# A change to a kernel

A Trainium2 kernel in raw Bass. Each change is traced through the code before it is run; then its result is given, and at the end why.

## The kernel

This version passes the check below. Parts that the changes do not touch are left out, as marked.

~~~python
from contextlib import ExitStack
import concourse.bass as bass
from concourse import mybir
F32 = mybir.dt.float32
BF16 = mybir.dt.bfloat16
I32 = mybir.dt.int32
I16 = mybir.dt.int16
U32 = mybir.dt.uint32
ALU = mybir.AluOpType
ACT = mybir.ActivationFunctionType
AX = mybir.AxisListType
P = 128
NODES, DIM = 2500, 256
HEADS, HEAD = 4, 64
EDGES = 80000
TILES = -(-NODES // P)
PAD = TILES * P
LAST = NODES - (TILES - 1) * P
GROUPS = EDGES // P
SPAN = 32
PASSES = -(-NODES // SPAN)
SUBS = GROUPS + PASSES
G = 4
QUADS = SUBS // G
RUN = 8
SUBS_RUN = RUN * G
# ... lines 27 to 29 left out
CHUNKS = -(-SUBS // P)
# ... lines 31 to 34 left out
HCOLS = HEAD + 1
ACC = HEADS * HCOLS
PEN = P + 1
ROWS = PEN + 2 * P
# ... lines 39 to 41 left out
EXPERTS, FF = 8, 1024
CAP = -(-5 * NODES // (4 * EXPERTS))
FCH = FF // P
# ... lines 45 to 50 stand in the diff
    eng.sem_inc(m.met, 1)
class Chain:
    def __init__(self, eng, sem, base):
        self.eng, self.sem, self.base, self.n = eng, sem, base, 0
    def step(self, ins, settled=None):
        self.n += 1
        ins.then_inc(self.sem, 1)
        self.eng.wait_ge(self.sem, self.base + self.n)
        if settled:
            settle(self.eng, settled)
def over_tiles(eng, body, count=TILES):
# ... lines 62 to 66 left out
def skewed(eng, turn):
    turn(0, 0, None, None)
    for n in range(1, 4):
        turn(n, n % 2, n - 1, (n - 1) % 2)
    with eng.Fori(2, TILES // 2) as it:
# ... lines 72 to 87 stand in the diff
    return not isinstance(n, int) or n >= 2
def sem_set(nc, ctx, prefix, names):
    sems = {}
    for name in names.split():
        if name[-1] == "*":
            sems[name[:-1]] = [semaphore(nc, ctx, f"{prefix}_{name[:-1]}{i}") for i in range(2)]
        else:
            sems[name] = semaphore(nc, ctx, f"{prefix}_{name}")
    return sems
def semaphore(nc, ctx, name):
    if isinstance(ctx, list):
        ctx.append(nc.alloc_semaphore(name=name))
        return ctx[-1]
    return ctx.enter_context(nc.semaphore(name))
# ... lines 102 to 105 left out
def memory(nc, ctx):
    m = Memory()
    def sb(name, shape, dt=F32):
        return ctx.enter_context(nc.sbuf_tensor(name, shape, dt))
    def dram(name, shape, dt=F32):
        return nc.dram_tensor(name, shape, dt, kind="Internal").ap()
    m.ident = sb("ident", [P, P])
    m.ones = sb("ones", [P, P])
    m.tri = sb("tri", [P, P])
    m.tile_ids = sb("tile_ids", [P, TILES, 2])
    m.expert_row = sb("expert_row", [P, EXPERTS])
    m.x = sb("x_rows", [P, TILES, DIM])
    m.xn = sb("xn_rows", [P, TILES, DIM + 1])
    m.xnt = sb("xnt_rows", [P, TILES, DIM])
    m.att_relu = sb("att_relu", [P, DIM])
# ... lines 121 to 128 stand in the diff
    m.idx = sb("src_cols", [P, SUBS_PAD], I32)
    m.cyclic = sb("cyclic_cols", [P, SUBS_PAD], BF16)
    m.links = sb("links", [1, 4, SUBS_PAD], BF16)
    m.keep = sb("keep_cols", [P, QUADS])
    m.final = sb("final_rows", [P, TILES], I32)
    m.bank = [ctx.enter_context(nc.psum_tensor(f"bank{i}", [P, 512], F32)) for i in range(8)]
    m.bias = sb("gat_bias", [P, DIM])
# ... lines 136 to 140 left out
    m.prepared = ctx.enter_context(nc.semaphore("prepared"))
    m.weights_in = [ctx.enter_context(nc.semaphore(f"weights_in{q}")) for q in range(2)]
    m.met = ctx.enter_context(nc.semaphore("met"))
    m.d_xl = dram("d_xl", (PAD, ROW))
    m.d_xr = dram("d_xr", (PAD, ROW3), BF16)
# ... lines 146 to 153 stand in the diff
        return ctx.enter_context(nc.sbuf_tensor(name, shape, dt))
    m.w_lr = sb("w_lr", [P, 2, 2, ROW])
    m.w_q = sb("w_q", [P, 2, DIM])
    m.w_k = sb("w_k", [P, 2, DIM])
    m.w_v = sb("w_v", [P, 2, DIM])
# ... lines 159 to 165 stand in the diff
    m.w1 = sb("w1_rows", [P, 2, 2, FF])
    m.w2 = sb("w2_rows", [P, 2, FCH, DIM])
    m.b1 = sb("b1_cols", [P, 2, FCH])
    m.b2 = sb("b2_cols", [P, 2, 2])
def prepare(nc, ctx, m, a):
    sb = lambda name, shape, dt=F32: ctx.enter_context(nc.sbuf_tensor(name, shape, dt))
    s = sem_set(nc, m.front, "pre", "weights att ids ident ones chain scaled fill")
    lane = sb("p_lane", [P, P], I32)
    ids = sb("p_ids", [P, TILES, 2], I32)
# ... lines 175 to 178 left out
    with nc.Block() as block:
        @block.sync
        def _(sp):
            full = TILES - 1
            sp.dma_start(m.x[:, 0:full, :], a.x[0:full * P, :].rearrange("(t p) c -> p t c", p=P)).then_inc(s["fill"], 16)
            sp.dma_start(att_raw[:, :], a.att.rearrange("h c -> (h c)").partition_broadcast(P)).then_inc(s["att"], 16)
            for half in range(2):
                rows = slice(half * P, half * P + P)
                sp.dma_start(m.w_lr[:, half, 0, 0:DIM], a.W_l[rows, :]).then_inc(s["weights"], 16)
                sp.dma_start(m.w_lr[:, half, 1, 0:DIM], a.W_r[rows, :]).then_inc(s["weights"], 16)
                sp.dma_start(m.w_q[:, half, :], a.W_qk[0, rows, :]).then_inc(s["weights"], 16)
                sp.dma_start(m.w_k[:, half, :], a.W_qk[1, rows, :]).then_inc(s["weights"], 16)
# ... lines 191 to 208 stand in the diff
            pool.iota(ids[:, :, 0], [[P, TILES]], base=0, channel_multiplier=1).then_inc(s["ids"], 1)
            pool.iota(ids[:, :, 1], [[P, TILES]], base=0, channel_multiplier=0).then_inc(s["ids"], 1)
            pool.iota(eids[:, :], [[1, EXPERTS]], base=0, channel_multiplier=0).then_inc(s["ids"], 1)
            pool.wait_ge(s["ones"], 4)
            pool.affine_select(out=m.ident[:, :], in_=m.ident[:, :], compare_op=ALU.not_equal, fill=1.0, base=0,
                               pattern=[[-1, P]], channel_multiplier=1).then_inc(s["ident"], 1)
            pool.affine_select(out=m.tri[:, :], in_=m.ones[:, :], compare_op=ALU.is_ge, fill=0.0, base=0,
                               pattern=[[1, P]], channel_multiplier=-1).then_inc(s["ident"], 1)
        @block.vector
        def _(dve):
            dve.wait_ge(s["ids"], 4)
            dve.tensor_copy(m.lane_up[:, :], lane[:, :]).then_inc(s["scaled"], 1)
            dve.tensor_copy(m.tile_ids[:, :, :], ids[:, :, :]).then_inc(s["scaled"], 1)
            dve.tensor_copy(m.lane[:, :], ids[:, 0:1, 0]).then_inc(s["scaled"], 1)
            dve.wait_ge(s["scaled"], 2)
            dve.tensor_scalar(m.xn[:, :, DIM], m.tile_ids[:, :, 0], float(NODES), None, ALU.is_lt).then_inc(s["scaled"], 1)
            dve.tensor_copy(m.expert_row[:, :], eids[:, :]).then_inc(s["scaled"], 1)
            dve.wait_ge(s["att"], 16)
            dve.tensor_scalar(att_lin[:, :], att_raw[:, :], 0.2, None, ALU.mult).then_inc(s["scaled"], 1)
            dve.tensor_scalar(m.att_relu[:, :], att_raw[:, :], 0.8, None, ALU.mult).then_inc(s["scaled"], 1)
            dve.wait_ge(s["weights"], 160)
            dve.wait_ge(s["scaled"], 6)
            for half in range(2):
                dve.tensor_tensor(wa[:, half, :], m.w_lr[:, half, 0, 0:DIM], att_lin[:, :], ALU.mult).then_inc(s["chain"], 1)
            for half in range(2):
                dve.wait_ge(s["chain"], half + 1)
                dve.tensor_reduce(m.w_lr[:, half, 0, DIM:ROW], wa[:, half, :].rearrange("p (h c) -> p h c", h=HEADS), AX.X, ALU.add)
def plan(nc, ctx, m, a):
    sb = lambda name, shape, dt=F32: ctx.enter_context(nc.sbuf_tensor(name, shape, dt))
# ... lines 238 to 256 left out
    turn = sb("n_turn", [PASSES, G])
# ... lines 258 to 270 left out
    rows = sb("n_rows", [P, CHUNKS, ROWS])
    held = sb("n_held", [P, 2, CHUNKS + 1])
    up = sb("n_up", [P, P])
    up_first = sb("n_up_first", [P, P])
    down = sb("n_down", [P, P])
# ... lines 276 to 291 left out
    half = 512
# ... lines 293 to 302 left out
    with nc.Block() as block:
        @block.sync
        def _(sp):
            sp.dma_start(ends_i[:, :], a.dst.rearrange("(g e) -> g e", e=P)[:, P - 1:P].rearrange("g e -> e g"),
                         allow_slow_non_contiguous=True).then_inc(s["ends"], 16)
            sp.wait_ge(s["tables"], 1)
            sp.dma_start(m.d_rel.rearrange("(c p) e -> p c e", p=P), rel16[:, :, :]).then_inc(s["stored"], 16)
            sp.wait_ge(s["tables"], 2)
            sp.dma_start(m.d_rows.rearrange("(c p) e -> p c e", p=P), rows[:, :, :]).then_inc(s["stored"], 16)
            sp.wait_ge(s["tables"], 3)
            sp.dma_start(m.links[0:1, :, :].rearrange("o k (c p) -> o (k c) p", p=P), links_t[:, :]).then_inc(s["stored"], 16)
            sp.wait_ge(s["stored"], 48)
        @block.gpsimd
        def _(pool):
# ... lines 317 to 334 left out
        def _(dve):
            ch = Chain(dve, s["chain"], 0)
            dve.wait_ge(s["iotas"], 8)
            dve.tensor_copy(number[:, :], number_i[:, :]).then_inc(s["chain"], 1)
            dve.tensor_scalar(limit[:, :], number_i[:, :], float(SPAN), None, ALU.mult).then_inc(s["chain"], 1)
            dve.tensor_scalar(hit[:, :, :], turn_i[:, :, :], 0.0, None, ALU.is_equal).then_inc(s["chain"], 1)
# ... lines 341 to 344 left out
            dve.tensor_scalar(inner[:, :], end_i[:, :], 0.0, None, ALU.not_equal).then_inc(s["chain"], 1)
            dve.tensor_scalar(quadrant[:, :], m.lane[:, :], float(SPAN), None, ALU.is_ge).then_inc(s["chain"], 1)
            dve.wait_ge(s["ends"], 16)
            dve.tensor_copy(ends[:, :], ends_i[:, :]).then_inc(s["chain"], 1)
            dve.wait_ge(s["chain"], 5)
            dve.tensor_reduce(turn[:, :], hit[:, :, :], AX.X, ALU.add).then_inc(s["chain"], 1)
            dve.tensor_reduce(inner1[:, :], inner[:, :], AX.X, ALU.min).then_inc(s["chain"], 1)
            dve.wait_ge(s["chain"], 7)
            dve.tensor_copy(lanes[:, :, :], turn[:, :].unsqueeze(2).to_broadcast([PASSES, G, SPAN])).then_inc(s["chain"], 1)
# ... lines 354 to 369 left out
            dve.tensor_scalar(row_of[:, :], place[:, :], float(GROUPS - 1), None, ALU.min).then_inc(s["places"], 1)
            dve.wait_ge(s["walkps"], 2)
            dve.tensor_scalar(m.base[:, :], ps_base, float(LAST_BASE), None, ALU.min).then_inc(s["chain"], 1)
# ... lines 373 to 375 left out
            dve.tensor_tensor(m.keep[:, 1:QUADS], held_at[:, 1:QUADS], held_at[:, 0:QUADS - 1], ALU.is_equal).then_inc(s["chain"], 1)
# ... lines 377 to 392 left out
            dve.tensor_copy(src[:, :, :], src_i[:, :, :]).then_inc(s["turned"], 1)
# ... lines 394 to 400 left out
            dve.tensor_tensor(cyc[:, :, :], cyc[:, :, :], inside[:, :, :], ALU.mult).then_inc(s["turned"], 1)
# ... lines 402 to 404 left out
            dve.tensor_tensor(single[:, :], dst[:, :, 0], dst[:, :, P - 1], ALU.is_equal).then_inc(s["chain"], 1)
            ch.n += 1
            dve.tensor_tensor(same[:, 0, :], ps_shift[:, 0, :], dst[:, :, 0], ALU.is_equal).then_inc(s["chain"], 1)
# ... lines 408 to 419 left out
            dve.tensor_tensor(links[:, 0, :], single[:, :], join[:, 0:CHUNKS], ALU.mult).then_inc(s["chain"], 1)
            dve.tensor_copy(links[:, 1, :], join[:, 0:CHUNKS]).then_inc(s["chain"], 1)
            dve.tensor_tensor(links[:, 2, :], single[:, :], goes_on[:, :], ALU.mult).then_inc(s["chain"], 1)
            dve.tensor_copy(links[:, 3, :], goes_on[:, :]).then_inc(s["chain"], 1)
# ... lines 424 to 470 left out
    sb = lambda name, shape, dt=F32: ctx.enter_context(nc.sbuf_tensor(name, shape, dt))
    s = sem_set(nc, m.front, "prj", "var rstd xn xn_kept norm_chain split_chain xtps xt kept right left keysps hi xl rest xr max stored_l* stored_r* neg")
    st = sb("a_st", [P, 6])
# ... lines 474 to 499 left out
            def tile(n, q):
                sp.wait_ge(s["xr"], n + 1)
                settle(sp, m)
                sp.dma_start(m.d_xr[bass.ds(n * P, P), :], xr3[:, q, :]).then_inc(s["stored_r"][q], 16)
# ... lines 504 to 508 left out
        def _(pool):
            pool.memset(neghalf[:, :], -0.5).then_inc(s["neg"], 1)
            pool.wait_ge(s["neg"], 1)
            def turn(lead, ql, lag, qg):
                if lead is not None:
                    pool.wait_ge(s["var"], lead + 1)
                    rstd_pool(pool, rs[:, :], ve[:, :], neghalf[:, :]).then_inc(s["rstd"], 1)
            skewed(pool, turn)
# ... lines 517 to 547 left out
            def tile(n, q, more=True):
                if more:
                    layer_norm(n + 2, q)
                if later(n) or n == 1:
                    key_maximum(n - 1, 1 - q)
                split(n, q)
# ... lines 554 to 612 left out
    sb = lambda name, shape, dt=F32: ctx.enter_context(nc.sbuf_tensor(name, shape, dt))
    s = sem_set(nc, m.front, "lam", "top shiftps shift xt keysps e ctxps ctx turnedps turned chain lam var rstd wqps wq bn mixps mix")
    mx = sb("l_mx", [P, 2])
    shift = sb("l_shift", [1, DIM])
# ... lines 617 to 624 left out
    st = sb("l_st", [P, 2, 6])
# ... lines 626 to 633 left out
        def _(sp):
            sp.wait_ge(m.prepared, m.zero_stored)
        @block.scalar
        def _(act):
            def tile(n, q):
                act.wait_ge(s["keysps"], n + 1)
                if later(n):
                    act.wait_ge(s["ctxps"], n - 1)
                act.activation(e[:, q, :], m.bank[q][:, 0:DIM], ACT.Exp).then_inc(s["e"], 1)
            over_tiles(act, tile)
        @block.gpsimd
        def _(pool):
            def tile(n, q):
                if later(n):
                    pool.wait_ge(s["keysps"], n - 1)
                pool.tensor_copy(xnt[:, q, :], m.xnt[:, bass.ds(n, 1), :].rearrange("p t c -> p (t c)")).then_inc(s["xt"], 1)
            over_tiles(pool, tile)
            pool.memset(neghalf[:, :], -0.5).then_inc(s["rstd"], 1)
            pool.wait_ge(s["rstd"], 1)
            pool.wait_ge(s["var"], 1)
            rstd_pool(pool, rs[:, :], ve[:, :], neghalf[:, :]).then_inc(s["rstd"], 1)
# ... lines 655 to 661 left out
            dve.tensor_tensor(shift[:, :], bk_row[:, :], m.bank[5][0:1, 0:DIM], ALU.subtract).then_inc(s["shift"], 1)
# ... lines 663 to 666 left out
                dve.tensor_copy(ctxt[:, half, :], m.bank[2 + half][:, 0:DIM + 1]).then_inc(s["ctx"], 1)
# ... lines 668 to 670 left out
            dve.tensor_copy(acc[:, :, :].rearrange("p h d -> p (h d)"), m.bank[7][:, :]).then_inc(s["turned"], 1)
# ... lines 672 to 686 left out
                dve.tensor_copy(m.w_mix[:, half, :], m.bank[2 + half][:, 0:DIM]).then_inc(s["mix"], 1)
            dve.tensor_copy(m.b_mix[:, :], m.bank[4][0:1, 0:DIM]).then_inc(s["mix"], 1)
# ... lines 689 to 743 left out
        self.turn, self.slot = turn + slot // RING, slot % RING
        self.k = self.turn * RING + self.slot
        self.at = self.slot % RUN
# ... lines 747 to 757 left out
def over_quads(eng, body, behind=0):
    for slot in range(RING):
        body(Quad(0, slot))
    with eng.Fori(1, TURNS - 1) as turn:
        for slot in range(RING):
            body(Quad(turn, slot))
    for slot in range(RING + behind):
        body(Quad(TURNS - 1, slot))
def attend(nc, ctx, m, a):
    sb = lambda name, shape, dt=F32: ctx.enter_context(nc.sbuf_tensor(name, shape, dt))
    s = sem_set(nc, m.sems, "att", "init idx sel edges summed relu score lin turned run top ends heads fwd bwd carried drop cols raised tops topped diff rr f fac ex prod selt agg old acc rows* links fixed")
    loaded = [m.sems.enter_context(nc.semaphore(f"att_loaded{r}")) for r in range(4)]
    stored = [m.sems.enter_context(nc.semaphore(f"att_stored{r}")) for r in range(4)]
# ... lines 771 to 778 left out
    rows = sb("e_rows", [P, 2, ROWS])
# ... lines 780 to 810 left out
        row = m.links[0:1, kind, bass.ds(o.run * SUBS_RUN, SUBS_RUN)]
        return row.unsqueeze(1).to_broadcast([1, HEADS, SUBS_RUN])
    with nc.Block() as block:
# ... lines 814 to 824 left out
            def load_rows(q):
                p = q.slot // RUN
                if q.since(2 * RUN):
                    sp.wait_ge(s["tops"], q.run - 1)
                    settle(sp, m)
                subs = bass.ds(q.run * SUBS_RUN, SUBS_RUN)
                sp.dma_start(rows[:, p, :], m.d_rows[subs, :].unsqueeze(0).to_broadcast([HEADS, SUBS_RUN, ROWS])).then_inc(s["rows"][p], 16)
            def store(q):
                r = q.slot % 4
                sp.wait_ge(s["acc"], q.k + 1)
                settle(sp, m)
                sp.dma_start(m.d_hist[bass.ds(q.k * P, P), :], flat(acc[:, r, :, :])).then_inc(stored[r], 16)
# ... lines 837 to 1032 left out
        def _(pe):
# ... lines 1034 to 1087 left out
            def quad(q):
                o = q.ago(RUN + q.at)
                at = q.at if o.exists() and q.since(RUN) else None
# ... lines 1091 to 1106 left out
        def _(act):
# ... lines 1108 to 1112 left out
            def weights(q):
# ... lines 1114 to 1119 left out
                for g in range(G):
                    for h in range(HEADS):
                        last = act.activation(prod[:, b, g, h, 0:HEAD], xl[:, q.slot * G + g, h * HEAD:h * HEAD + HEAD], ACT.Copy,
                                              scale=prod[:, b, g, h, HEAD:HCOLS])
# ... lines 1124 to 1137 left out
                if q.since(WEIGH_LAG):
                    weights(q.ago(WEIGH_LAG))
            act.wait_ge(s["init"], 4)
# ... lines 1141 to 1147 stand in the diff
    acc = sb("u_acc", [P, TILES, HEADS, HCOLS])
    den = sb("u_den", [P, 2, 4 * HEADS])
    out = sb("u_out", [P, 2, 4, DIM])
    low = sb("u_low", [P, 2, 4, DIM])
    hid = sb("u_hid", [P, 2, 4, DIM])
    st = sb("u_st", [P, 4, 6])
# ... lines 1154 to 1156 left out
    ve2 = sb("u_ve2", [P, TILES])
    rs1 = sb("u_rs1", [P, TILES])
    rs2 = sb("u_rs2", [P, TILES])
# ... lines 1160 to 1166 stand in the diff
    ex = sb("u_ex", [P, TILES, EXPERTS])
    tot = sb("u_tot", [P, TILES])
    best = sb("u_best", [P, TILES])
    which = sb("u_which", [P, TILES])
    hot = sb("u_hot", [P, TILES, EXPERTS])
    total = sb("u_total", [P, EXPERTS, TILES])
# ... lines 1173 to 1176 left out
    kept = sb("u_kept", [P, TILES])
    at = sb("u_at", [P, TILES])
# ... lines 1179 to 1189 left out
    def mix(n):
        return ps_mix[n // 4 % 2][n % 4 // 2][:, n % 2 * DIM:n % 2 * DIM + DIM]
    with nc.Block() as block:
        @block.sync
# ... lines 1194 to 1203 stand in the diff
                pool.indirect_dma_start(acc[:, n, :, :].rearrange("p h c -> p (h c)"), None, m.d_hist,
                                        bass.IndirectOffsetOnAxis(ap=m.final[:, n:n + 1], axis=0)).then_inc(fetched[n // 4], 16)
            def roots(b, var, ve, rs, done):
                cols = slice(4 * b, 4 * b + 4)
                pool.wait_ge(s[var], b + 1)
                rstd_pool(pool, rs[:, cols], ve[:, cols], neghalf[:, :]).then_inc(s[done], 1)
            for b in range(FOURS + 1):
                if b < FOURS:
# ... lines 1212 to 1222 stand in the diff
            def lows(b):
                q = b % 2
                act.wait_ge(s["out"], b + 1)
                if b >= 2:
                    act.wait_ge(s["hid"], 2 * b - 3)
                act.activation(low[:, q, :, :], out[:, q, :, :], ACT.Relu, scale=-1.0).then_inc(s["neg_part"], 1)
                act.wait_ge(s["neg_part"], b + 1)
                act.activation(low[:, q, :, :], low[:, q, :, :], ACT.Exp, scale=-1.0).then_inc(s["low_e"], 1)
# ... lines 1231 to 1237 stand in the diff
                        act.wait_ge(s["logits"], n - 1)
                    act.copy(normt[:, n % 2, :], ps_t[n % 2][:, 0:DIM]).then_inc(s["normt"], 1)
            for b in range(FOURS + 3):
                if b < FOURS:
# ... lines 1242 to 1247 left out
        def _(dve):
            dve.wait_ge(m.constants, CONSTANTS)
            dve.tensor_tensor(b_row[:, :], m.b_mix[:, :], beta[0:1, :], ALU.add).then_inc(s["row"], 1)
# ... lines 1251 to 1255 left out
                dve.tensor_scalar(den[:, q, :], sums[:, :, HEAD], 1e-16, None, ALU.add).then_inc(s["den"], 1)
# ... lines 1257 to 1268 left out
                dve.scalar_tensor_tensor(out=hid[:, q, :, :], in0=out[:, q, :, :], scalar=0.0, in1=low[:, q, :, :], op0=ALU.max, op1=ALU.add).then_inc(s["hid"], 1)
                dve.wait_ge(s["hid"], 2 * b + 1)
                dve.scalar_tensor_tensor(out=hid[:, q, :, :], in0=hid[:, q, :, :], scalar=-1.0, in1=m.xn[:, tiles, 0:DIM], op0=ALU.add, op1=ALU.add).then_inc(s["hid"], 1)
# ... lines 1272 to 1278 left out
                dve.tensor_scalar(ve1[:, tiles], mv1[:, tiles, 1], LN_EPS, None, ALU.add).then_inc(s["var1"], 1)
            def residual(b):
                q, tiles = b % 2, slice(4 * b, 4 * b + 4)
                for i in range(4):
                    n = 4 * b + i
                    dve.scalar_tensor_tensor(out=hid[:, q, i, :], in0=hid[:, q, i, :], scalar=mv1[:, n, 0:1], in1=gamma[:, :],
                                             op0=ALU.subtract, op1=ALU.mult).then_inc(s["turned"], 1)
                dve.wait_ge(s["rstd1"], b + 1)
                dve.wait_ge(s["mixps"], 4 * b + 4)
# ... lines 1288 to 1298 stand in the diff
                dve.wait_ge(s["aggr2"], 4 * b + 4)
                dve.tensor_scalar(ve2[:, tiles], mv2[:, tiles, 1], LN_EPS, None, ALU.add).then_inc(s["var2"], 1)
            def shifts(b):
                tiles = slice(4 * b, 4 * b + 4)
# ... lines 1303 to 1305 left out
            for b in range(FOURS + 3):
# ... lines 1307 to 1312 left out
                if 1 <= b < FOURS + 1:
                    hidden(b - 1)
            ch = Chain(dve, s["gate_chain"], 0)
# ... lines 1316 to 1321 stand in the diff
            dve.tensor_tensor(lg[:, :, :], by_tile(ps_log), each(mx), ALU.subtract).then_inc(s["gex"], 1)
            dve.wait_ge(s["gexed"], 1)
# ... lines 1324 to 1330 left out
            dve.tensor_tensor(hot[:, :, :], experts_row, each(which), ALU.is_equal).then_inc(s["oh"], 1)
# ... lines 1332 to 1334 left out
            ch.step(dve.tensor_tensor(upto[:, :, :], upto[:, :, :], total[:, :, :], ALU.subtract))
            ch.step(dve.tensor_tensor(pos[:, :, :], by_tile(ps_pos), upto[:, :, :].rearrange("p e n -> p n e"), ALU.add))
            ch.step(dve.tensor_tensor(pos[:, :, :], pos[:, :, :], hot[:, :, :], ALU.mult))
            ch.step(dve.tensor_reduce(posr[:, :], pos[:, :, :], AX.X, ALU.add))
# ... lines 1339 to 1346 stand in the diff
        @block.tensor
        def _(pe):
            pe.wait_ge(s["row"], 1)
# ... lines 1350 to 1383 left out
def load_expert(sp, m, a, e, q):
    one = bass.ds(e, 1)
    sp.dma_start(m.w1[:, q, :, :], a.w1[one].rearrange("e (c p) f -> p (e c) f", p=P)).then_inc(m.weights_in[q], 16)
    sp.dma_start(m.w2[:, q, :, :], a.w2[one].rearrange("e (c p) d -> p (e c) d", p=P)).then_inc(m.weights_in[q], 16)
    sp.dma_start(m.b1[:, q, :], a.b1[one].rearrange("e (c p) -> p (e c)", p=P), allow_slow_non_contiguous=True).then_inc(m.weights_in[q], 16)
# ... lines 1389 to 1568 stand in the diff
def graph_block(nc, x, src, dst, W_l, W_r, att, bias, gamma, beta, W_qk, b_qk, W_v, b_v, mix_gamma, mix_beta,
                gate_w, gate_b, w1, b1, w2, b2, out):
    a = Arrays()
    a.x, a.src, a.dst, a.out = x, src, dst, out
    a.W_l, a.W_r, a.att, a.bias, a.gamma, a.beta = W_l, W_r, att, bias, gamma, beta
    a.W_qk, a.b_qk, a.W_v, a.b_v, a.mix_gamma, a.mix_beta = W_qk, b_qk, W_v, b_v, mix_gamma, mix_beta
    a.gate_w, a.gate_b, a.w1, a.b1, a.w2, a.b2 = gate_w, gate_b, w1, b1, w2, b2
    with ExitStack() as whole:
# ... lines 1577 to 1585 left out
        nc.all_engine_barrier()
        with ExitStack() as buffers:
# ... lines 1588 to 1594 stand in the diff
    import numpy as _np
    import concourse.bacc as _bacc
# ... lines 1597 to 1600 left out
    for name in _INS:
        a = _np.ascontiguousarray(inputs[name])
        arrays[f"in_{name}_dram"] = a
        args.append(nc.dram_tensor(f"in_{name}_dram", a.shape, _mybir.dt.from_np(a.dtype), kind="ExternalInput").ap())
    args.append(nc.dram_tensor("out_0_dram", (NODES, DIM), F32, kind="ExternalOutput").ap())
# ... lines 1606 to 1608 left out
~~~

## The check

Each version is built for the chip and then run in the instruction-level simulator with its race detector on. The run must end, and the outputs must be finite and agree with the reference within bounds. A version can fail by a data race, a semaphore race, a deadlock, NaN or inf, wrong values, a read of memory that it has not written, or a refusal by the build. The simulator fills memory that was never written with NaN and refuses most reads of bytes that still belong to an earlier tile.

## Change 1, to the kernel above

~~~diff
--- before.py
+++ after.py
@@ -45,6 +45,9 @@
 CT = -(-CAP // 4)
 CTS = [CT, CT, CT, CAP - 3 * CT]
 TRASH = EXPERTS * CAP
+HEAD_COLS = DIM + 4
+PACK = HEAD_COLS + DIM
+ZERO_ROWS = 4
 LN_EPS = 1e-5
 CONSTANTS = 16 * 16
 def settle(eng, m):
@@ -72,16 +75,6 @@
         turn(it * 2, 0, it * 2 - 1, 1)
         turn(it * 2 + 1, 1, it * 2, 0)
     turn(None, None, TILES - 1, (TILES - 1) % 2)
-def over_fours(eng, body, tail=0):
-    for n in range(4):
-        body(n, n)
-    with eng.Fori(1, TILES // 4 - tail) as it:
-        for r in range(4):
-            body(it * 4 + r, r)
-    for n in range(TILES - 4 * tail, TILES):
-        body(n, n % 4)
-def turns(n, r):
-    return n // 4 if isinstance(n, int) else (n - r) // 4
 def uses(n, q):
     return n // 2 if isinstance(n, int) else (n - q) // 2
 def later(n):
@@ -121,8 +114,6 @@
     m.key_max = sb("key_max", [P, 2, TILES])
     m.w_mix = sb("w_mix", [P, 2, DIM])
     m.b_mix = sb("b_mix", [1, DIM])
-    m.slot = sb("slot", [P, TILES], I32)
-    m.share = sb("share", [P, TILES])
     m.lane = sb("lane", [P, 1])
     m.lane_up = sb("lane_up", [P, P], BF16)
     m.base = sb("xr_base", [1, QUADS], I32)
@@ -146,8 +137,7 @@
     m.d_rel = dram("d_rel", (SUBS_PAD, P), BF16)
     m.d_rows = dram("d_rows", (SUBS_PAD, ROWS))
     m.d_hist = dram("d_hist", (QUADS * P, ACC))
-    m.d_in = dram("d_in", (TRASH + PAD, DIM))
-    m.d_out = dram("d_out", (TRASH, DIM))
+    m.d_in = dram("d_in", (TRASH + PAD, PACK))
     return m
 def front_memory(nc, ctx, m):
     def sb(name, shape, dt=F32):
@@ -159,7 +149,7 @@
     m.bv = sb("b_v", [P, DIM])
     m.bk_row = sb("b_k_row", [1, DIM])
     m.cols = sb("lambda_cols", [P, 2, 4])
-    m.zero = sb("zero", [P, 2048])
+    m.zero = sb("zero", [P, ZERO_ROWS, PACK])
 def back_memory(nc, ctx, m):
     def sb(name, shape, dt=F32):
         return ctx.enter_context(nc.sbuf_tensor(name, shape, dt))
@@ -191,18 +181,17 @@
                 sp.dma_start(m.w_v[:, half, :], a.W_v[rows, :]).then_inc(s["weights"], 16)
             sp.wait_ge(s["ones"], 4)
             sp.dma_start(m.x[0:LAST, full, :], a.x[full * P:NODES, :]).then_inc(s["fill"], 16)
-            total = TRASH * DIM
-            m.zero_stored = 16 * -(-total // (P * 2048))
-            for lo in range(0, total, P * 2048):
-                n = min(P * 2048, total - lo) // 2048
-                sp.dma_start(m.d_in.rearrange("r c -> (r c)")[lo:lo + n * 2048].rearrange("(p c) -> p c", c=2048),
-                             m.zero[0:n, :]).then_inc(m.prepared, 16)
+            m.zero_stored = 16 * -(-(TRASH + ZERO_ROWS) // (P * ZERO_ROWS))
+            for lo in range(0, TRASH + ZERO_ROWS, P * ZERO_ROWS):
+                n = min(P * ZERO_ROWS, TRASH + ZERO_ROWS - lo) // ZERO_ROWS
+                sp.dma_start(m.d_in[lo:lo + n * ZERO_ROWS, :].rearrange("(p r) c -> p r c", r=ZERO_ROWS),
+                             m.zero[0:n, :, :]).then_inc(m.prepared, 16)
             sp.wait_ge(s["weights"], 160)
             sp.wait_ge(s["fill"], 32)
         @block.gpsimd
         def _(pool):
             pool.memset(m.x[:, TILES - 1, :], 0.0).then_inc(s["ones"], 1)
-            pool.memset(m.zero[:, :], 0.0).then_inc(s["ones"], 1)
+            pool.memset(m.zero[:, :, :], 0.0).then_inc(s["ones"], 1)
             pool.memset(m.ones[:, :], 1.0).then_inc(s["ones"], 1)
             pool.memset(m.ident[:, :], 0.0).then_inc(s["ones"], 1)
             pool.iota(lane[:, :], [[1, P]], base=1, channel_multiplier=0).then_inc(s["ids"], 1)
@@ -1141,7 +1130,7 @@
             over_quads(act, quad, behind=WEIGH_LAG)
 def node_update(nc, ctx, m, a):
     sb = lambda name, shape, dt=F32: ctx.enter_context(nc.sbuf_tensor(name, shape, dt))
-    s = sem_set(nc, m.sems, "upd", "init row den share out neg_part low_e mixps hid stats1 aggr1 var1 rstd1 turned x1 stats2 aggr2 var2 rstd2 shift norm normps normt logits gex gexed oh posps gate_chain placed scattered")
+    s = sem_set(nc, m.sems, "upd", "init row den share out neg_part low_e mixps hid stats1 aggr1 var1 rstd1 turned x1 stats2 aggr2 var2 rstd2 shift norm normps normt logits gex gexed oh posps gate_chain packed placed kept scattered")
     fetched = [m.sems.enter_context(nc.semaphore(f"upd_fetched{b}")) for b in range(TILES // 4)]
     bias, gamma, beta, gate_w, gate_b = m.bias, m.gamma, m.beta, m.gate_w, m.gate_b
     FOURS = TILES // 4
@@ -1160,7 +1149,9 @@
     shift = sb("u_shift", [P, TILES])
     neghalf = sb("u_neghalf", [P, 4])
     b_row = sb("u_b_row", [1, DIM])
-    norms = sb("u_norms", [P, TILES, DIM])
+    pack = sb("u_pack", [P, TILES, PACK])
+    norms = pack[:, :, 0:DIM]
+    x1 = pack[:, :, HEAD_COLS:PACK]
     normt = sb("u_normt", [P, 2, DIM])
     mx = sb("u_mx", [P, TILES])
     lg = sb("u_lg", [P, TILES, EXPERTS])
@@ -1194,10 +1185,19 @@
         def _(sp):
             for e in range(2):
                 load_expert(sp, m, a, e, e)
+            for b in range(FOURS):
+                sp.wait_ge(s["x1"], 4 * b + 4)
+                if b < FOURS - 1:
+                    sp.dma_start(a.out[4 * b * P:(4 * b + 4) * P, :].rearrange("(t p) c -> p t c", p=P), x1[:, 4 * b:4 * b + 4, :]).then_inc(s["kept"], 16)
+            full = TILES - 1
+            sp.dma_start(a.out[4 * (FOURS - 1) * P:full * P, :].rearrange("(t p) c -> p t c", p=P), x1[:, 4 * (FOURS - 1):full, :]).then_inc(s["kept"], 16)
+            sp.dma_start(a.out[full * P:NODES, :], x1[0:LAST, full, :]).then_inc(s["kept"], 16)
+            sp.wait_ge(s["kept"], 16 * (FOURS + 1))
         @block.gpsimd
         def _(pool):
             pool.memset(neghalf[:, :], -0.5).then_inc(s["init"], 1)
             pool.memset(go_on[:, :, :], 1.0).then_inc(s["init"], 1)
+            pool.memset(pack[:, :, DIM + 2:HEAD_COLS], 0.0).then_inc(s["packed"], 1)
             pool.wait_ge(s["init"], 2)
             pool.memset(go_on[:, :, 0:1], 0.0).then_inc(s["init"], 1)
             for n in range(TILES):
@@ -1212,11 +1212,12 @@
                     roots(b, "var1", ve1, rs1, "rstd1")
                 if b >= 1:
                     roots(b - 1, "var2", ve2, rs2, "rstd2")
+            pool.wait_ge(s["packed"], 3)
             pool.wait_ge(s["placed"], 1)
             pool.wait_ge(s["norm"], TILES)
             for n in range(TILES):
                 pool.indirect_dma_start(m.d_in, bass.IndirectOffsetOnAxis(ap=place_all[:, n:n + 1], axis=0),
-                                        norms[:, n, :], None).then_inc(s["scattered"], 16)
+                                        pack[:, n, :], None).then_inc(s["scattered"], 16)
             pool.wait_ge(s["scattered"], 16 * TILES)
         @block.scalar
         def _(act):
@@ -1231,7 +1232,7 @@
             def normals(b):
                 act.wait_ge(s["shift"], b + 1)
                 for n in range(4 * b, 4 * b + 4):
-                    act.activation(norms[:, n, :], m.x[:, n, :], ACT.Identity, bias=shift[:, n:n + 1], scale=rs2[:, n:n + 1]).then_inc(s["norm"], 1)
+                    act.activation(norms[:, n, :], x1[:, n, :], ACT.Identity, bias=shift[:, n:n + 1], scale=rs2[:, n:n + 1]).then_inc(s["norm"], 1)
                 for n in range(4 * b, 4 * b + 4):
                     act.wait_ge(s["normps"], n + 1)
                     if n >= 2:
@@ -1288,11 +1289,11 @@
                 for i in range(4):
                     n = 4 * b + i
                     dve.wait_ge(s["turned"], n + 1)
-                    dve.scalar_tensor_tensor(out=m.x[:, n, :], in0=hid[:, q, i, :], scalar=rs1[:, n:n + 1], in1=mix(n),
+                    dve.scalar_tensor_tensor(out=x1[:, n, :], in0=hid[:, q, i, :], scalar=rs1[:, n:n + 1], in1=mix(n),
                                              op0=ALU.mult, op1=ALU.add).then_inc(s["x1"], 1)
                 for i in range(4):
                     dve.wait_ge(s["x1"], 4 * b + i + 1)
-                    dve.bn_stats(st[:, i, :], m.x[:, 4 * b + i, :]).then_inc(s["stats2"], 1)
+                    dve.bn_stats(st[:, i, :], x1[:, 4 * b + i, :]).then_inc(s["stats2"], 1)
                 for i in range(4):
                     dve.wait_ge(s["stats2"], 4 * b + i + 1)
                     dve.bn_aggr(mv2[:, 4 * b + i, :], st[:, i, :]).then_inc(s["aggr2"], 1)
@@ -1316,6 +1317,7 @@
             each = lambda t: t[:, :].unsqueeze(2).to_broadcast([P, TILES, EXPERTS])
             experts_row = m.expert_row[:, :].unsqueeze(1).to_broadcast([P, TILES, EXPERTS])
             by_tile = lambda t: t.rearrange("p (n e) -> p n e", n=TILES)
+            dve.tensor_scalar(pack[:, :, DIM], m.tile_ids[:, :, 0], 1.0, None, ALU.add).then_inc(s["packed"], 1)
             ch.step(dve.tensor_scalar(trash[:, :], m.tile_ids[:, :, 0], float(TRASH), None, ALU.add))
             dve.wait_ge(s["logits"], TILES)
             ch.step(dve.tensor_reduce(mx[:, :], by_tile(ps_log), AX.X, ALU.max))
@@ -1339,8 +1341,7 @@
             ch.step(dve.tensor_scalar(kept[:, :], posr[:, :], float(CAP), None, ALU.is_le))
             ch.step(dve.tensor_scalar(at[:, :], posr[:, :], float(CAP), -1.0, ALU.min, ALU.add))
             ch.step(dve.scalar_tensor_tensor(out=at[:, :], in0=which[:, :], scalar=float(CAP), in1=at[:, :], op0=ALU.mult, op1=ALU.add))
-            ch.step(dve.tensor_copy(m.slot[:, :], at[:, :]))
-            dve.tensor_tensor(m.share[:, :], best[:, :], kept[:, :], ALU.mult)
+            dve.tensor_tensor(pack[:, :, DIM + 1], best[:, :], kept[:, :], ALU.mult).then_inc(s["packed"], 1)
             ch.step(dve.tensor_tensor(at[:, :], at[:, :], trash[:, :], ALU.subtract))
             ch.step(dve.tensor_tensor(at[:, :], at[:, :], kept[:, :], ALU.mult))
             dve.tensor_tensor(place_all[:, :], at[:, :], trash[:, :], ALU.add).then_inc(s["placed"], 1)
@@ -1389,180 +1390,165 @@
     sp.dma_start(m.b2[:, q, :], a.b2[one].rearrange("e (c p) -> p (e c)", p=P), allow_slow_non_contiguous=True).then_inc(m.weights_in[q], 16)
 def experts(nc, ctx, m, a):
     sb = lambda name, shape, dt=F32: ctx.enter_context(nc.sbuf_tensor(name, shape, dt))
-    s = sem_set(nc, m.sems, "exp", "rows* rowst rowsb up hid down y yt yb stored*")
+    s = sem_set(nc, m.sems, "exp", "rows* blank free index rowst rowsb up hid down y yt shared tested mended out stored*")
     w1, w2, b1, b2 = m.w1, m.w2, m.b1, m.b2
-    rows = sb("f_rows", [P, 2, 4, DIM])
-    rowst = sb("f_rowst", [P, 2, CAP])
+    rows = sb("f_rows", [P, 2, 4, PACK])
+    token = sb("f_token", [P, 2, 4])
+    index = sb("f_index", [P, 2, 4], I32)
+    rowst = sb("f_rowst", [P, 2, 2, CAP])
     hid = sb("f_hid", [P, FCH, CAP])
-    yt = sb("f_yt", [P, 2, CAP])
-    y = sb("f_y", [P, 2, 4, DIM])
+    yt = sb("f_yt", [P, 2, 4 * CT])
+    ys = sb("f_ys", [P, 4, DIM])
+    bad = sb("f_bad", [P, 3, 4, DIM], I32)
+    subst = sb("f_subst", [P, 3, 2, DIM])
+    out = sb("f_out", [P, 2, 4, DIM])
+    HUGE = 3.4028234663852886e38
     WL = 16 * 4
-    def over_experts(eng, body):
-        body(0, 0, 0)
-        body(1, 1, 0)
-        with eng.Fori(1, EXPERTS // 2) as it:
-            body(it * 2, 0, it)
-            body(it * 2 + 1, 1, it)
     with nc.Block() as block:
         @block.sync
         def _(sp):
-            def store(e, q):
-                for j, n in enumerate(CTS):
-                    sp.wait_ge(s["yb"], e * 4 + j + 1)
-                    settle(sp, m)
-                    sp.dma_start(m.d_out[bass.ds(e * CAP + j * CT, n), :], y[0:n, q, j, :]).then_inc(s["stored"][q], 16)
-            def expert(e, q, turn):
-                if later(e):
-                    sp.wait_ge(s["y"], (e - 1) * 2)
-                    settle(sp, m)
-                    load_expert(sp, m, a, e, q)
-                for j, n in enumerate(CTS):
-                    sp.dma_start(rows[0:n, q, j, :], m.d_in[bass.ds(e * CAP + j * CT, n), :]).then_inc(s["rows"][q], 16)
-                if later(e):
-                    store(e - 2, q)
-            over_experts(sp, expert)
-            for e in (EXPERTS - 2, EXPERTS - 1):
-                store(e, e % 2)
+            def load_rows(e):
+                q = e % 2
+                if e >= 2:
+                    sp.wait_ge(s["out"], (e - 1) * 2)
+                for j in range(4):
+                    lo = e * CAP + j * CT
+                    sp.dma_start(rows[0:CT, q, j, :], m.d_in[lo:lo + CT, :]).then_inc(s["rows"][q], 16)
+            load_rows(0)
+            load_rows(1)
+            for e in range(2, EXPERTS):
+                sp.wait_ge(s["y"], (e - 1) * 2)
+                load_expert(sp, m, a, e, e % 2)
+                load_rows(e)
             for q in range(2):
                 sp.wait_ge(s["stored"][q], 64 * (EXPERTS // 2))
+        @block.gpsimd
+        def _(pool):
+            pool.memset(yt[:, :, CAP:4 * CT], 0.0).then_inc(s["blank"], 1)
+            for i, value in enumerate((0.0, 1e4, -1e4)):
+                pool.memset(subst[:, i, :, :], value).then_inc(s["blank"], 1)
+            for e in range(EXPERTS):
+                q = e % 2
+                pool.wait_ge(s["index"], 2 * e + 2)
+                for j, n in enumerate(CTS):
+                    if j % 2 == 0:
+                        pool.wait_ge(s["out"], 2 * e + j // 2 + 1)
+                    pool.indirect_dma_start(a.out, bass.IndirectOffsetOnAxis(ap=index[0:n, q, j:j + 1], axis=0), out[0:n, q, j, :], None,
+                                            bounds_check=NODES - 1, oob_is_err=False).then_inc(s["stored"][q], 16)
         @block.tensor
         def _(pe):
-            def expert(e, q, turn):
-                pe.wait_ge(s["rows"][q], (turn + 1) * 64)
-                if later(e) or e >= 1:
-                    pe.wait_ge(s["y"], e * 2)
+            def turn_rows(e):
+                q = e % 2
+                pe.wait_ge(s["rows"][q], (e // 2 + 1) * 64)
+                if e >= 1:
                     pe.wait_ge(s["rowsb"], e * 2)
                 for half in range(2):
                     for j, n in enumerate(CTS):
                         last = pe.transpose(m.bank[half][:, j * CT:j * CT + n], rows[0:n, q, j, half * P:half * P + P], m.ident[0:n, 0:n])
                     last.then_inc(s["rowst"], 1)
-                pe.wait_ge(m.weights_in[q], (turn + 1) * WL)
+            def widen(e):
+                q = e % 2
+                pe.wait_ge(m.weights_in[q], (e // 2 + 1) * WL)
                 pe.wait_ge(s["rowsb"], e * 2 + 2)
                 for f in range(FCH):
-                    if not (isinstance(e, int) and e == 0 and f < 2):
+                    if e >= 1 or f >= 2:
                         pe.wait_ge(s["hid"], e * FCH + f - 1)
                     for half in range(2):
-                        last = pe.matmul(m.bank[2 + f % 2][:, 0:CAP], w1[:, q, half, f * P:f * P + P], rowst[:, half, :],
+                        last = pe.matmul(m.bank[2 + f % 2][:, 0:CAP], w1[:, q, half, f * P:f * P + P], rowst[:, q, half, :],
                                          start=(half == 0), stop=(half == 1))
                     last.then_inc(s["up"], 1)
-                for out in range(2):
+            def narrow(e):
+                q = e % 2
+                for to in range(2):
+                    if e >= 1:
+                        pe.wait_ge(s["y"], 2 * e - 1 + to)
                     for f in range(FCH):
-                        pe.wait_ge(s["hid"], e * FCH + f + 1)
-                        last = pe.matmul(m.bank[4 + out][:, 0:CAP], w2[:, q, f, out * P:out * P + P], hid[:, f, :],
+                        if to == 0:
+                            pe.wait_ge(s["hid"], e * FCH + f + 1)
+                        last = pe.matmul(m.bank[4 + to][:, 0:CAP], w2[:, q, f, to * P:to * P + P], hid[:, f, :],
                                          start=(f == 0), stop=(f == FCH - 1))
                     last.then_inc(s["down"], 1)
+            def turn_back(e):
                 pe.wait_ge(s["y"], e * 2 + 2)
-                for j, n in enumerate(CTS):
-                    if j % 2 == 0 and not (isinstance(e, int) and e == 0):
-                        pe.wait_ge(s["yb"], e * 4)
-                    for out in range(2):
-                        last = pe.transpose(m.bank[6 + j // 2][0:n, (j % 2) * DIM + out * P:(j % 2) * DIM + out * P + P],
-                                            yt[:, out, j * CT:j * CT + n], m.ident[:, :])
+                for j in range(4):
+                    if j % 2 == 0 and e >= 1:
+                        pe.wait_ge(s["shared"], 2 * e - 1 + j // 2)
+                    for to in range(2):
+                        last = pe.transpose(m.bank[6 + j // 2][0:CT, (j % 2) * DIM + to * P:(j % 2) * DIM + to * P + P],
+                                            yt[:, to, j * CT:j * CT + CT], m.ident[:, :])
                     last.then_inc(s["yt"], 1)
-            over_experts(pe, expert)
+            pe.wait_ge(s["blank"], 1)
+            turn_rows(0)
+            for e in range(EXPERTS):
+                widen(e)
+                if e >= 1:
+                    turn_back(e - 1)
+                if e + 1 < EXPERTS:
+                    turn_rows(e + 1)
+                narrow(e)
+            turn_back(EXPERTS - 1)
         @block.scalar
         def _(act):
-            def expert(e, q, turn):
+            def keep_rows(e):
                 for half in range(2):
                     act.wait_ge(s["rowst"], e * 2 + 1 + half)
-                    act.copy(rowst[:, half, :], m.bank[half][:, 0:CAP]).then_inc(s["rowsb"], 1)
-                act.wait_ge(m.weights_in[q], (turn + 1) * WL)
+                    act.copy(rowst[:, e % 2, half, :], m.bank[half][:, 0:CAP]).then_inc(s["rowsb"], 1)
+            keep_rows(0)
+            for e in range(EXPERTS):
+                q = e % 2
+                act.wait_ge(m.weights_in[q], (e // 2 + 1) * WL)
                 for f in range(FCH):
                     act.wait_ge(s["up"], e * FCH + f + 1)
                     act.activation(hid[:, f, :], m.bank[2 + f % 2][:, 0:CAP], ACT.Relu, bias=b1[:, q, f:f + 1]).then_inc(s["hid"], 1)
-                for out in range(2):
-                    act.wait_ge(s["down"], e * 2 + out + 1)
-                    if later(e) or e >= 1:
+                if e + 1 < EXPERTS:
+                    keep_rows(e + 1)
+                for to in range(2):
+                    act.wait_ge(s["down"], e * 2 + to + 1)
+                    if e >= 1:
                         act.wait_ge(s["yt"], e * 4)
-                    act.activation(yt[:, out, :], m.bank[4 + out][:, 0:CAP], ACT.Identity, bias=b2[:, q, out:out + 1]).then_inc(s["y"], 1)
-            over_experts(act, expert)
+                    act.activation(yt[:, to, 0:CAP], m.bank[4 + to][:, 0:CAP], ACT.Identity, bias=b2[:, q, to:to + 1]).then_inc(s["y"], 1)
         @block.vector
         def _(dve):
-            def expert(e, q, turn):
-                if later(e):
-                    dve.wait_ge(s["stored"][q], turn * 64)
-                for j, n in enumerate(CTS):
-                    dve.wait_ge(s["yt"], e * 4 + j // 2 * 2 + 2)
-                    dve.tensor_copy(y[0:n, q, j, :], m.bank[6 + j // 2][0:n, (j % 2) * DIM:(j % 2) * DIM + DIM]).then_inc(s["yb"], 1)
-            over_experts(dve, expert)
-def combine(nc, ctx, m, a):
-    sb = lambda name, shape, dt=F32: ctx.enter_context(nc.sbuf_tensor(name, shape, dt))
-    s = sem_set(nc, m.sems, "cmb", "init places gated chain out stored*")
-    slot = [sb(f"c_slot{r}", [P, 1], I32) for r in range(4)]
-    y = [sb(f"c_y{r}", [P, DIM]) for r in range(4)]
-    fetched = [m.sems.enter_context(nc.semaphore(f"cmb_fetched{r}")) for r in range(4)]
-    ys = sb("c_ys", [P, 2, 2, DIM])
-    bad = sb("c_bad", [P, 3, 2, DIM], I32)
-    subst = sb("c_subst", [P, 3, 2, DIM])
-    out = sb("c_out", [P, 2, 2, DIM])
-    HUGE = 3.4028234663852886e38
-    CH = 5
-    PAIRS = TILES // 2
-    def over_pairs(eng, body):
-        body(0, 0)
-        body(1, 1)
-        with eng.Fori(1, PAIRS // 2 - 1) as it:
-            body(it * 2, 0)
-            body(it * 2 + 1, 1)
-        body(PAIRS - 2, 0)
-        body(PAIRS - 1, 1)
-    with nc.Block() as block:
-        @block.gpsimd
-        def _(pool):
-            for i, value in enumerate((0.0, 1e4, -1e4)):
-                pool.memset(subst[:, i, :, :], value).then_inc(s["init"], 1)
-            def tile(n, r):
-                if not isinstance(n, int) or n >= 4:
-                    pool.wait_ge(fetched[r], turns(n, r) * 16)
-                pool.tensor_copy(slot[r][:, :], m.slot[:, bass.ds(n, 1)]).then_inc(s["places"], 1)
-                pool.wait_ge(s["places"], n + 1)
-                if not isinstance(n, int) or n >= 4:
-                    pool.wait_ge(s["gated"], n - 3)
-                settle(pool, m)
-                pool.indirect_dma_start(y[r][:, :], None, m.d_out, bass.IndirectOffsetOnAxis(ap=slot[r][:, 0:1], axis=0)).then_inc(fetched[r], 16)
-            over_fours(pool, tile)
-        @block.vector
-        def _(dve):
-            dve.wait_ge(s["init"], 3)
-            def pair(t, q):
-                ch = Chain(dve, s["chain"], t * CH)
-                one = ys[:, q, :, :]
-                dve.wait_ge(s["gated"], t * 2 + 2)
-                dve.tensor_tensor(bad[:, 0, :, :], one, one, ALU.not_equal)
-                dve.tensor_scalar(bad[:, 1, :, :], one, HUGE, None, ALU.is_gt).then_inc(s["chain"], 1)
-                dve.tensor_scalar(bad[:, 2, :, :], one, -HUGE, None, ALU.is_lt).then_inc(s["chain"], 1)
-                ch.n = 2
-                dve.wait_ge(s["chain"], t * CH + 2)
+            def tokens(e):
+                q = e % 2
+                dve.wait_ge(s["rows"][q], (e // 2 + 1) * 64)
+                if e >= 2:
+                    dve.wait_ge(s["stored"][q], e // 2 * 64)
+                ids = rows[0:CT, q, :, DIM]
+                dve.tensor_scalar(token[0:CT, q, :], ids, 0.0, float(4 * PAD), ALU.is_equal, ALU.mult).then_inc(s["index"], 1)
+                dve.wait_ge(s["index"], 2 * e + 1)
+                dve.scalar_tensor_tensor(out=index[0:CT, q, :], in0=token[0:CT, q, :], scalar=-1.0, in1=ids,
+                                         op0=ALU.add, op1=ALU.add).then_inc(s["index"], 1)
+            def results(e, i):
+                q, two, k = e % 2, slice(2 * i, 2 * i + 2), 2 * e + i
+                one, flaw = ys[0:CT, two, :], bad[0:CT, :, two, :]
+                dve.wait_ge(s["yt"], e * 4 + 2 * i + 2)
+                if e >= 1:
+                    dve.wait_ge(s["out"], k - 1)
+                dve.tensor_tensor(one, m.bank[6 + i][0:CT, :].rearrange("p (j c) -> p j c", j=2),
+                                  rows[0:CT, q, two, DIM + 1:DIM + 2].to_broadcast([CT, 2, DIM]), ALU.mult).then_inc(s["shared"], 1)
+                dve.wait_ge(s["shared"], k + 1)
+                dve.tensor_tensor(flaw[:, 0, :, :], one, one, ALU.not_equal).then_inc(s["tested"], 1)
+                dve.tensor_scalar(flaw[:, 1, :, :], one, HUGE, None, ALU.is_gt).then_inc(s["tested"], 1)
+                dve.tensor_scalar(flaw[:, 2, :, :], one, -HUGE, None, ALU.is_lt).then_inc(s["tested"], 1)
+                dve.wait_ge(s["tested"], 3 * k + 3)
                 settle(dve, m)
-                for i in range(3):
-                    ch.step(dve.copy_predicated(one, bad[:, i, :, :], subst[:, i, :, :]), settled=m if i < 2 else None)
-                if later(t):
-                    dve.wait_ge(s["stored"][q], uses(t, q) * 16)
-                dve.tensor_tensor(out[:, q, :, :], one, m.x[:, bass.ds(t * 2, 2), :], ALU.add).then_inc(s["out"], 2)
-                assert ch.n == CH
-            over_pairs(dve, pair)
-        @block.scalar
-        def _(act):
-            def tile(n, r):
-                act.wait_ge(fetched[r], (turns(n, r) + 1) * 16)
-                if not isinstance(n, int) or n >= 4:
-                    act.wait_ge(s["out"], n - 2 - r % 2)
-                act.activation(ys[:, r // 2, r % 2, :], y[r][:, :], ACT.Copy, scale=m.share[:, bass.ds(n, 1)]).then_inc(s["gated"], 1)
-            over_fours(act, tile)
-        @block.sync
-        def _(sp):
-            def pair(t, q):
-                sp.wait_ge(s["out"], t * 2 + 2)
-                settle(sp, m)
-                if isinstance(t, int) and t == PAIRS - 1:
-                    lo = t * 2 * P
-                    sp.dma_start(a.out[lo:lo + P, :], out[:, q, 0, :]).then_inc(s["stored"][q], 16)
-                    sp.dma_start(a.out[lo + P:NODES, :], out[0:LAST, q, 1, :]).then_inc(s["stored"][q], 16)
-                else:
-                    sp.dma_start(a.out[bass.ds(t * 2 * P, 2 * P), :].rearrange("(t p) c -> p t c", p=P), out[:, q, :, :]).then_inc(s["stored"][q], 16)
-            over_pairs(sp, pair)
-            sp.wait_ge(s["stored"][0], 16 * (PAIRS // 2))
-            sp.wait_ge(s["stored"][1], 16 * (PAIRS // 2 + 1))
+                for p in range(3):
+                    dve.copy_predicated(one, flaw[:, p, :, :], subst[0:CT, p, :, :]).then_inc(s["mended"], 1)
+                    dve.wait_ge(s["mended"], 3 * k + p + 1)
+                    if p < 2:
+                        settle(dve, m)
+                if e >= 2:
+                    dve.wait_ge(s["stored"][q], e // 2 * 64)
+                dve.tensor_tensor(out[0:CT, q, two, :], one, rows[0:CT, q, two, HEAD_COLS:PACK], ALU.add).then_inc(s["out"], 1)
+            dve.wait_ge(s["blank"], 4)
+            for e in range(EXPERTS):
+                tokens(e)
+                if e >= 1:
+                    results(e - 1, 0)
+                    results(e - 1, 1)
+            for i in range(2):
+                results(EXPERTS - 1, i)
 _INS = ["x", "src", "dst", "L0_gnn_W_l", "L0_gnn_W_r", "L0_gnn_att", "L0_gnn_bias", "L0_gnn_gamma", "L0_gnn_beta",
         "L0_mix_W_qk", "L0_mix_b_qk", "L0_mix_W_v", "L0_mix_b_v", "L0_mix_gamma", "L0_mix_beta", "L0_ffn_gate_w",
         "L0_ffn_gate_b", "L0_ffn_w1", "L0_ffn_b1", "L0_ffn_w2", "L0_ffn_b2"]
@@ -1588,7 +1574,7 @@
             attend(nc, buffers, m, a)
         with ExitStack() as back:
             back_memory(nc, back, m)
-            for stage in (node_update, experts, combine):
+            for stage in (node_update, experts):
                 with ExitStack() as buffers:
                     stage(nc, buffers, m, a)
 def kernel(**inputs):
~~~

### Trace

1. Hunks in order.
- Constants: `HEAD_COLS` 260, `PACK` 516, `ZERO_ROWS` 4.
- `over_fours`, `turns`, `m.slot`, `m.share` and `m.d_out` removed; `m.d_in` becomes 5688 x 516.
- `m.zero` becomes [P, 4, 516], with new zero stores on `m.prepared`.
- `node_update`: `pack` replaces `norms`, and `x1` is a view of it. New semaphores `packed` and `kept`; new stores to `a.out`; the scatter writes whole packed rows.
- `experts`: unrolled and software-pipelined, banks 0-7, new `token`, `index`, `ys`, `bad`, `subst`, `out`, and an indirect scatter to `a.out`.
- `combine` deleted, along with its waits.

2. Zero stores. CAP = 391, CT = 98, CTS = 98, 98, 98, 97, TRASH = 3128. The loop over 3132 rows steps by 512, giving 7 stores. The last starts at 3072 with n = 60 // 4 = 15, ending exactly at 3132. `m.zero_stored` = 16*7 = 112, and `lam` waits for that attribute. The highest row read later is 7*391 + 294 + 98 = 3129 (exclusive), so row 3128 is the furthest and it is zeroed.

3. Who writes all 516 columns of `pack`? Columns 0:256 come from ACT (`norm`), 256 from DVE (id+1), 257 from DVE (share), 258:260 from the Pool memset, 260:516 from DVE (`x1`). Pool waits `packed` >= 3, which is the total of one Pool and two DVE increments, so no subset meets it. It also waits `placed` (late in DVE order, after every `x1` write) and `norm` >= 20. Every byte of the scatter source is ordered.

4. `x1` readers. ACT reads it after `shift`, and `shift` follows DVE's own waits on `x1`. SP waits 4b+4, stores four tiles for b = 0..3, then tiles 16..18, then 68 rows: 6 stores, and `kept` waits 16*6 = 96. All 2500 rows are stored before the block's SP stream ends. Nothing rewrites `x1`.

5. Space in `node_update`. `pack` is 41280 bytes against 20480, so does it fit?
- Printed persistent tensors: 81028 bytes, taking `SUBS_PAD` as 768, since its line is left out.
- `gamma`, `beta`, `gate_w` and `gate_b` have left-out shapes, about 2144 bytes more.
- Back memory: 16384 + 16384 + 64 + 16 = 32848.
- Stage: `acc` 20800, `out`/`low`/`hid` 24576, `pack` 41280, `normt` 2048, `b_row` 1024, seven 640-byte gate tensors 4480, small ones about 1680; about 95890.
The sum is near 211910 bytes. The Trainium skill (SBUF) gives about 208 KiB usable, 212992 bytes. It fits by about 1 KiB, but left-out shapes make this an estimate. `experts` adds about 69 KB to the same 116 KB and is comfortable.

6. Row loads and reuse. `load_rows(e)` puts 64 on `rows[q]`; PE and DVE wait (e//2+1)*64. Reuse for e = 2 waits `out` >= 2, meaning both `results(0, i)` finished. Those follow `yt` of expert 0, which PE issued after `turn_rows(0)`; matmuls complete in order, so every reader of the slot is done. For e = 7 the wait is 12 = experts 0..5 done, as needed for slot 1. Weights: `y` >= (e-1)*2 means expert e-2's narrow pass and `b2` reads ended.

7. Does the pipeline deadlock? PE: turn_rows(0), widen(0), turn_rows(1), narrow(0), widen(1), turn_back(0), turn_rows(2), narrow(1). `turn_rows(2)` needs rows 2, which need `out` 2, which needs `yt` 4 from `turn_back(0)`, already issued. That needs `y` 2: ACT performs keep_rows(1) first, served by turn_rows(1) before narrow(0), then both `y`. ACT at e = 1 runs hid, keep_rows(2), then y(1), matching PE's order. SP at e = 3 waits `y` 4, supplied by narrow(1), before `turn_rows(3)`. DVE's `tokens(2)` waits `stored[0]` >= 64, supplied by Pool from expert 0's index and `out`, neither later than that point. The last trip closes with turn_back(7) after `y` 16. No cycle.

8. PSUM banks.
- Banks 0/1: turn_rows(e) waits `rowsb` 2e; ACT reads half 0 while PE fills the other bank.
- Banks 2/3: `hid` >= 8e+f-1; for e = 1, f = 0 that is 7, so f = 6 left bank 2.
- Banks 4/5: narrow(1) waits `y` 1, then 2, the two evacuations in order.
- Banks 6/7: turn_back(e) waits `shared` 2e-1 and 2e; result k increments `shared` to k+1, so k = 2e-2 and 2e-1 have been read.
No two engines share a bank unordered.

9. SBUF reuse on chip. `hid` for e+1 is written after y(e), which waited for both `down` counts. `rowst` alternates by q, and the earlier widen ended before. `yt` for e waits `yt` count 4e. Column 391 of `yt` is zeroed by Pool's first memset, for which PE waits `blank` >= 1, the first increment of one in-order stream. Each transposed bank has rows 0:98 and all 512 columns written before DVE reads them.

10. Row 97 of the fourth block is the next expert's first row, or for the last expert row 3128. Its result is share times zero plus x, finite, and the scatter uses only 97 rows there.

11. Indices. A filled slot holds id+1: token 0, then 0 - 1 + id+1 = id. An empty slot gives 10240 - 1 = 10239. Padded tokens give 2500..2559. Both exceed `bounds_check=NODES-1` with `oob_is_err=False`, so they are dropped. Are destinations unique? Each real token holds one slot, so yes. Dropped tokens go to `TRASH + id` and keep the `x1` already in `a.out`, matching share 0 in the old form.

12. DVE `results`. `one` is PSUM times an SBUF broadcast of share, only one PSUM input. `shared` k+1, `tested` 3k+3 and `mended` 3k+p+1 match two results per expert. Reuse of `ys` half i waits `out` >= k-1, which is result k-2. `settle` stays ahead of each copy_predicated. All SBUF operands start at partition 0.

13. Pool to `a.out`. Waits `index` 2e+2 and `out` 2e+1, 2e+2 cover blocks 0-1 and 2-3. `out` and `index` for e are rewritten after `stored[q]` >= (e//2)*64, the complete count of e-2. Pool cannot issue e+2 until then, so no mixed count arises. The final wait is 256 per slot, 16 DMAs each.

14. Semaphore total: `exp` gains 6, `upd` 2, `cmb` loses 11, so fewer than before. Left-out users of removed names cannot be checked.

15. Weighing: no failing step. The riskiest new access is the scatter onto rows of `a.out` stored in the previous stage; `sp.wait_ge(s["kept"], 16 * (FOURS + 1))` closes it. The remaining doubt is the narrow space margin of step 5. The forecast is a pass.

Verdict before the run: it passes the check (chance of passing: 82 in 100).

### Result

The version passed the check. It also gave the right result on a Trainium2 chip.

## Why change 1 passed

A near version produced NaN or inf:

~~~text
NonfiniteError: d_in has 25088 nan elements, 49.6124031007752%
~~~

From that version to this one:

~~~diff
--- before.py
+++ after.py
@@ -48,5 +48,5 @@
 HEAD_COLS = DIM + 4
 PACK = HEAD_COLS + DIM
-ZERO_ROWS = 8
+ZERO_ROWS = 4
 LN_EPS = 1e-5
 CONSTANTS = 16 * 16
@@ -150,5 +150,5 @@
     m.bk_row = sb("b_k_row", [1, DIM])
     m.cols = sb("lambda_cols", [P, 2, 4])
-    m.zero = sb("zero", [P, ZERO_ROWS, HEAD_COLS])
+    m.zero = sb("zero", [P, ZERO_ROWS, PACK])
 def back_memory(nc, ctx, m):
     def sb(name, shape, dt=F32):
@@ -182,8 +182,8 @@
             sp.wait_ge(s["ones"], 4)
             sp.dma_start(m.x[0:LAST, full, :], a.x[full * P:NODES, :]).then_inc(s["fill"], 16)
-            m.zero_stored = 16 * -(-TRASH // (P * ZERO_ROWS))
-            for lo in range(0, TRASH, P * ZERO_ROWS):
-                n = min(P * ZERO_ROWS, TRASH - lo) // ZERO_ROWS
-                sp.dma_start(m.d_in[lo:lo + n * ZERO_ROWS, 0:HEAD_COLS].rearrange("(p r) c -> p r c", r=ZERO_ROWS),
+            m.zero_stored = 16 * -(-(TRASH + ZERO_ROWS) // (P * ZERO_ROWS))
+            for lo in range(0, TRASH + ZERO_ROWS, P * ZERO_ROWS):
+                n = min(P * ZERO_ROWS, TRASH + ZERO_ROWS - lo) // ZERO_ROWS
+                sp.dma_start(m.d_in[lo:lo + n * ZERO_ROWS, :].rearrange("(p r) c -> p r c", r=ZERO_ROWS),
                              m.zero[0:n, :, :]).then_inc(m.prepared, 16)
             sp.wait_ge(s["weights"], 160)
~~~

The riskiest place is the read of empty expert slots. `load_rows` reads whole blocks, `m.d_in[lo:lo + CT, :]`, which is 98 rows of 516 columns, whether or not a token was scattered there. The line that keeps it right is the zero store to `m.d_in[lo:lo + n * ZERO_ROWS, :]`, fed from `m.zero` of width `PACK`. Its 7 stores cover rows 0 to 3131, and the furthest row read is 3128.

The near version stored only columns `0:HEAD_COLS`, which is 260. The `x1` part, columns 260 to 515, stayed unwritten in every slot without a token. The message fits one block load: 98 * 256 = 25088, and 25088 / (98 * 516) = 49.61%. All 98 rows of that block were therefore empty; which expert it was is not shown.

That version also ended its stores at row 3127. Row 3128 would then rest on token 0 being dropped; the message does not report that row.

The deciding rule comes from the check: unwritten memory is NaN. The index 10239 exceeds `bounds_check=NODES-1`, so those rows are not written to `a.out`; on a chip the near version's leftovers would likely be dropped too (not run).

The trace in hindsight. The forecast was right. Step 2 decided it by bounding the zeroed rows: 3072 + 15 * 4 = 3132 against a read end of 3129. It checked the rows but did not say that the store must also span all 516 columns, which is where the near version failed. Step 15 named the scatter onto `a.out` as the riskiest access instead; its `kept` wait of 96 does close that one. Step 5 rested partly on left-out shapes; its printed terms recount to 81028 (with `SUBS_PAD` taken as 768) and 32848, its stage terms, some of them left out of the listing, sum to about 95890, and the passing build settles the doubt about space. Step 14's left-out users of removed names are settled likewise.

To carry over. When extra columns are packed into a DRAM row that is later loaded whole, check that the initial fill spans every column as well as every row the fixed-size loads reach, including slots no scatter fills.
